# A change to a kernel

A Trainium2 kernel in raw Bass. Each change is traced through the code before it is run; then its result is given, and at the end why.

## The inputs

From the reference program:

~~~python
kernel_name = 'mk_xattn_seq_d4_seqx_r8_01e98c'
~~~

The reference program's inputs, by name, type and shape:

~~~text
x: float32 [16, 128, 256]
ctx_1024: float32 [16, 128, 128]
pos_1xS: int32 [1, 128]
mask_BxS_ik0: int32 [16, 128]
mask_BxS2_bk0: bool [16, 128]
L0_xattn_W_mem: float32 [256, 128]
L0_xattn_W_gate: float32 [256, 512]
L0_xattn_b_gate: float32 [256]
L0_xattn_norm_w: float32 [256]
L1_xattn_ln_in_w: float32 [256]
L1_xattn_ln_post_attn_w: float32 [256]
L1_xattn_ln_post_cross_w: float32 [256]
L1_xattn_v_qkv: float32 [256, 768]
L1_xattn_l_qkv: float32 [256, 768]
L1_xattn_v_dense: float32 [256, 256]
L1_xattn_l_dense: float32 [256, 256]
L1_xattn_cq_w: float32 [256, 128]
L1_xattn_ckv_w: float32 [128, 256]
L1_xattn_cdense_w: float32 [128, 256]
L1_xattn_v_gate: float32 [256, 688]
L1_xattn_v_up: float32 [256, 688]
L1_xattn_v_down: float32 [688, 256]
L1_xattn_l_gate: float32 [256, 688]
L1_xattn_l_up: float32 [256, 688]
L1_xattn_l_down: float32 [688, 256]
L2_xattn_ln_q_g: float32 [256]
L2_xattn_ln_q_b: float32 [256]
L2_xattn_Wq: float32 [256, 1024]
L2_xattn_Wkv: float32 [128, 2048]
L2_xattn_Wo: float32 [1024, 256]
L2_xattn_attn_gate: float32 [1]
L2_xattn_ln_ff_g: float32 [256]
L2_xattn_ln_ff_b: float32 [256]
L2_xattn_W1: float32 [256, 1024]
L2_xattn_W2: float32 [1024, 256]
L2_xattn_ff_gate: float32 [1]
L3_xattn_ln_q_g: float32 [256]
L3_xattn_ln_q_b: float32 [256]
L3_xattn_Wq: float32 [256, 1024]
L3_xattn_Wkv: float32 [128, 2048]
L3_xattn_Wo: float32 [1024, 256]
L3_xattn_attn_gate: float32 [1]
L3_xattn_ln_ff_g: float32 [256]
L3_xattn_ln_ff_b: float32 [256]
L3_xattn_W1: float32 [256, 1024]
L3_xattn_W2: float32 [1024, 256]
L3_xattn_ff_gate: float32 [1]
~~~

## The kernel

This version passes the check below. Parts that the changes do not touch are left out, as marked.

~~~python
from contextlib import ExitStack
import numpy as np
import concourse.bass as bass
from concourse import mybir
F32 = mybir.dt.float32
BF16 = mybir.dt.bfloat16
I32 = mybir.dt.int32
U8 = mybir.dt.uint8
ALU = mybir.AluOpType
ACT = mybir.ActivationFunctionType
AX_X = mybir.AxisListType.X
P = 128
B = 16
D = 256
DC = D // P
ROWS = 2
UNITS = 2
ITERS = B // (ROWS * UNITS)
TOK = ROWS * P
BANKS = 8
BANK = 512
HEADS = 16
QUAD = 4
GROUPS = HEADS // QUAD
HD1 = D // HEADS
# ... lines 26 to 29 left out
EXPERTS = 2
# ... lines 31 to 38 left out
P_RING = 4
PT_RING = 2
SKEW_T = 2
SKEW_O = 3
def layout(parts):
    table, at = {}, 0
    for name, chunks, width in parts:
# ... lines 46 to 59 left out
A_, B_ = range(UNITS)
def here(*steps):
    return [(s, 0) for s in steps]
def ahead(*steps):
    return [(s, 1) for s in steps]
def attention(streams):
    groups = [(kind, u, b, g) for kind, u in streams for b in range(ROWS) for g in range(GROUPS)]
    slots = []
    for i in range(len(groups) + SKEW_O):
        slot = []
        if i < len(groups):
            slot += here(("scores",) + groups[i])
        if 0 <= i - SKEW_T < len(groups):
            slot += here(("turn",) + groups[i - SKEW_T])
        if 0 <= i - SKEW_O < len(groups):
            slot += here(("values",) + groups[i - SKEW_O])
        slots.append(slot)
    return slots
def weave(slots, *sides):
    filled = [list(slot) for slot in slots]
# ... lines 80 to 91 stand in the diff
    return ([("nT", u)] + [("k2", u, j) for j in range(IC // 2)]
            + [("v2", u, b, j) for b in range(ROWS) for j in range(2)] + [("q2", u, j) for j in range(IC // 2)])
def pre_ff2(u):
    return [("nT", u)]
def steps_memory(norms, pre):
    second = [[(k, u) for k in ("mixT", "gate0", "out0", "end")] for u in range(UNITS)]
# ... lines 98 to 117 stand in the diff
    h = len(hidden(A_))
    return weave([here(s) for s in hidden(A_) + hidden(B_) + [("down", A_), ("down", B_)]],
                 (here(*pre_mlp1(B_)), 0, h - 4),
                 (ahead(*norms), h, h + 2),
                 (ahead(*pre), 2 * h, 2 * h + 1),
                 (here(("end", A_)), 2 * h + 1, 2 * h + 1),
                 (here(("end", B_)), 2 * h + 1, 2 * h + 1))
def steps_attn2(norms, pre):
    def tail(u):
        return [("oT2", u, b, j) for b in range(ROWS) for j in range(2)] + [("wo", u), ("end", u)]
    n = ROWS * GROUPS
    return weave(attention([("media", A_), ("media", B_)]),
                 (here(*pre_attn2(B_)), 0, n - 2),
                 (here(*tail(A_)), n + SKEW_O, n + SKEW_O + 2),
                 (ahead(*norms), n, n + 1),
                 (ahead(*pre), n + SKEW_O + 2, 2 * n + SKEW_O - 1),
                 (here(*tail(B_)), 2 * n + SKEW_O - 1, 2 * n + SKEW_O - 1))
def steps_ff2(norms, pre):
    def hidden(u):
        return [("w1", u, j) for j in range(F2C // 2)]
    h = F2C // 2
    return weave([here(s) for s in hidden(A_) + hidden(B_) + [("w2", A_), ("w2", B_)]],
                 (here(*pre_ff2(B_)), 0, 0),
# ... lines 141 to 171 stand in the diff
        self.of_kind, self.place = {}, {}
        for s in self.prologue + self.own:
            n = self.of_kind.get(s[0], 0)
            self.place[s] = n
            self.of_kind[s[0]] = n + 1
        self.base = dict(before)
        self.after = {k: before.get(k, 0) + ITERS * self.of_kind.get(k, 0) for k in {*before, *self.of_kind}}
        jobs = [s for s, _ in body if "mm" in EVENTS[s[0]]]
        self.bank = {s: i % BANKS for i, s in enumerate(jobs)}
    def count(self, step, event, it):
        kind = step[0]
        before = PRIME.get((kind, event), 0) + self.base.get(kind, 0)
        return it * self.of_kind[kind] + (before + self.place[step] + 1)
# ... lines 185 to 189 left out
for _i in range(len(PLAN)):
    PHASES.append(Phase(_i, PHASES[-1].after if PHASES else {}))
def between(ph):
    if ph is PHASES[0]:
        return [(ph, 0, s) for s in ph.norms + ph.pre]
    old = PHASES[ph.index - 1] if ph else PHASES[-1]
    return [(ph, 0, s) if early else (old, ITERS - 1, s)
            for s, early in (old.weave(ph.norms, ph.pre) if ph else old.weave([], []))]
# ... lines 198 to 205 stand in the diff
        def sb(name, shape, dt=F32):
            return ctx.enter_context(nc.sbuf_tensor(name, shape, dt))
        sems = {}
        for kind, events in EVENTS.items():
            for e in events:
                sems[kind, e] = ctx.enter_context(nc.semaphore(f"{kind}_{e}"))
        def sem(name):
            return ctx.enter_context(nc.semaphore(name))
# ... lines 214 to 216 left out
        x_in = [sem(f"x_in{u}") for u in range(UNITS)]
        xT_in = [sem(f"xT_in{u}") for u in range(UNITS)]
        ctx_in = [sem(f"ctx_in{u}") for u in range(UNITS)]
# ... lines 220 to 230 left out
        ctxT = [sb(f"ctxT{u}", [P, TOK]) for u in range(UNITS)]
        xn = [sb(f"xn{u}", [P, ROWS, EXPERTS, D]) for u in range(UNITS)]
        xT = [sb(f"xT{u}", [P, EXPERTS, DC, TOK]) for u in range(UNITS)]
        hT = [sb(f"hT{u}", [P, EXPERTS * F1C * TOK]) for u in range(UNITS)]
# ... lines 235 to 240 left out
        rinv = sb("rinv", [P, 2, QUAD])
        rsum0 = sb("rsum0", [P, UNITS, ROWS])
        rinv0 = sb("rinv0", [P, UNITS, ROWS])
        stats = sb("stats", [P, UNITS, ROWS, 6])
        aggr = sb("aggr", [P, UNITS, ROWS, 2])
        ms = sb("ms", [P, UNITS, 4, ROWS])
        rstd = sb("rstd", [P, UNITS, ROWS, EXPERTS])
        vm_here = sb("vm_here", [P, UNITS, ROWS, EXPERTS])
        minus_half = sb("minus_half", [P, ROWS])
        eps = sb("eps", [P, 2, ROWS])
# ... lines 251 to 254 left out
        head_rows = sb("head_rows", [P, 8 + HEADS])
        rope_tab = sb("rope_tab", [P, 2 * HD1])
        rope = sb("rope", [P, 2, HD1])
# ... lines 258 to 262 left out
        vm = sb("vm", [P, B, EXPERTS])
        media = p_ring[2][0:1, :].bitcast(U8)
        media16 = sb("media16", [1, B, P], BF16)
        ones16 = sb("ones16", [1, P], BF16)
        pos_i = pT_ring[0][:, 0:P].bitcast(I32)
        pos_f = pT_ring[1][:, 0:2 * P].rearrange("p (a t) -> p a t", a=2)
        pos_hot = p_ring[0][:, 0:P]
        token = sb("token", [P, 1])
# ... lines 271 to 277 stand in the diff
        def weight(buf, table, name):
            at, chunks, width = table[name]
            return buf[:, at:at + chunks * width].rearrange("p (c n) -> p c n", c=chunks)
        def head_width(kind):
            return {"self": HD1, "cross": HDC, "media": HD2}[kind]
        def v_view(kind, u):
            w = head_width(kind) + 1
            at = ROWS * HEADS * (HD1 + 1) if kind == "cross" else 0
            return v[u][:, at:at + ROWS * HEADS * w].rearrange("p (b h w) -> p b h w", b=ROWS, h=HEADS)
        class View:
            pass
        views = []
        for u in range(UNITS):
            w = View()
            h = hT[u]
# ... lines 293 to 295 left out
            w.coT = h[:, 1792:2048]
# ... lines 297 to 300 left out
            w.k_flat = h[:, 512:1024]
            w.ck_flat = h[:, 2048:2304]
            w.k1 = kbd[u][:, :].rearrange("p (b h t) -> p b h t", b=ROWS, h=HEADS)
# ... lines 304 to 321 left out
        def wait(eng, ph, it, step, event, back=0):
            eng.wait_ge(sems[step[0], event], ph.count(step, event, it - back))
# ... lines 324 to 327 left out
        def run(eng, stages, ready=None):
# ... lines 329 to 348 left out
        def _(sp):
            for dst, src in ((rope_tab, "rope_tab"), (token, "token"), (pos_i, "pos"), (tt, "tt"), (media, "media"),
                             (gates, "gates"), (ident, "ident"), (causal, "causal"), (head_rows, "head_rows"),
                             (vec, "vec"), (rows0, "rows0")):
                sp.dma_start(dst[:, :] if len(dst.shape) == 2 else dst[:, :, :], dram[src]).then_inc(consts_in, 16)
            sp.dma_start(w_ff[:, 0:W0_COLS], dram["w0"]).then_inc(weights_ff, 16)
            sp.dma_start(w_att[:, 0:W1A_COLS], dram["w1a"]).then_inc(weights_att, 16)
            for (kind, event), n in PRIME.items():
                if n:
                    sp.sem_inc(sems[kind, event], n)
            sp.sem_inc(primed, 1)
            def load_ctx(ph, it, u, reader):
                wait(sp, ph, it, reader, "mm", back=1)
                sp.dma_start(ctxT[u][:, :].rearrange("p (b t) -> p b t", b=ROWS),
                             dram["ctxT"][:, rows(it, u), :]).then_inc(ctx_in[u], 16)
            def ended(ph):
                wait(sp, ph, ITERS - 1, ("end", B_), "done")
            for ph in PHASES:
                if ph.index == 0:
                    with sp.Fori(0, ITERS) as it:
                        for u in range(UNITS):
                            wait(sp, ph, it, ("gate0", u), "mm", back=1)
# ... lines 371 to 373 left out
                            wait(sp, ph, it, ("out0", u), "fused", back=1)
                            sp.dma_start(views[u].x0, dram["x"][:, rows(it, u), :]).then_inc(x_in[u], 16)
                if ph.index == 1:
                    for u in range(UNITS):
                        wait(sp, PHASES[0], ITERS - 1, ("mem", u), "mm")
# ... lines 379 to 401 left out
                if ph.index == 6:
                    with sp.Fori(0, ITERS) as it:
                        for u in range(UNITS):
                            wait(sp, ph, it, ("end", u), "done")
                            sp.dma_start(out[:, rows(it, u), :], x_all[:, rows(it, u), :]).then_inc(out_done, 16)
            sp.wait_ge(out_done, 16 * ITERS * UNITS)
        @block.tensor
        def _(pe):
            def mm(dst, lhsT, rhs, first, last):
                return pe.matmul(dst, lhsT, rhs, start=first, stop=last)
            def done(ins, s):
                ins.then_inc(sems[s[0], "mm"], 1)
            def turn(s, dst_of, blocks):
# ... lines 415 to 425 left out
            def mem(ph, it, s, bank):
# ... lines 427 to 431 left out
            def score0(ph, it, s, bank):
# ... lines 433 to 435 left out
                wait(pe, ph, it, ("memT", u), "copied")
# ... lines 437 to 441 left out
            def turn0(ph, it, s, bank):
                wait(pe, ph, it, ("score0", s[1]), "exp")
                turn(s, ph.bank[s], [p_ring[s[1]][:, b * P:(b + 1) * P] for b in range(ROWS)])
            def mix0(ph, it, s, bank):
                u = s[1]
                wait(pe, ph, it, ("turn0", u), "copied")
                wait(pe, ph, it, ("mem", u), "copied")
                for b in range(ROWS):
                    t = mm(bank[:, b * D:(b + 1) * D], pT_ring[u][:, b * P:(b + 1) * P], views[u].mem[:, b, :], True, True)
                done(t, s)
            def mixT(ph, it, s, bank):
                u = s[1]
                wait(pe, ph, it, ("mix0", u), "normed")
                turn(s, ph.bank[s], [views[u].mix[:, b, c * P:(c + 1) * P] for b in range(ROWS) for c in range(DC)])
            def gate0(ph, it, s, bank):
                u = s[1]
                wg = weight(w_ff, W0, "gate")
                wait(pe, ph, it, ("mixT", u), "copied")
                for b in range(ROWS):
                    for c in range(2 * DC):
                        lhsT = views[u].xT0[:, c, b * P:(b + 1) * P] if c < DC else views[u].mixT[:, b, c - DC, :]
                        t = mm(bank[:, b * D:(b + 1) * D], lhsT, wg[:, c, :], c == 0, c == 2 * DC - 1)
# ... lines 464 to 470 stand in the diff
                wait(pe, ph, it, ("xvT", u), "copied")
                wait(pe, ph, it, ("xlT", u), "copied")
                for e in range(EXPERTS):
                    for c in range(DC):
                        t = mm(bank[:, :], xT[u][:, e, c, b * P:(b + 1) * P],
                               weight(w_att, W1A, f"qkv{e}")[:, c, 0:2 * D], e + c == 0, e + c == 2)
                done(t, s)
            def v1(ph, it, s, bank):
# ... lines 479 to 485 left out
            def qkT(ph, it, s, bank):
                u, at = s[1], 0 if s[0] == "qT" else D
                wait(pe, ph, it, ("qk", u, ROWS - 1), "sum")
                turn(s, ph.bank[s], [qk_of(u, b)[:, at + c * P:at + (c + 1) * P] for b in range(ROWS) for c in range(DC)])
            def scores(ph, it, s, bank):
                kind, u, b, g = s[1:]
                w = views[u]
# ... lines 493 to 504 stand in the diff
                    wait(pe, ph, it, ("k2", u, g), "copied")
                    settle(pe, "tensor")
                    mm(bank[:, :], ones16[0:1, :], media16[0:1, row(it, u, b), :].broadcast_to([1, QUAD, P]), True, False)
                    for m in (2 * g, 2 * g + 1):
                        half = (m % 2) * 2 * P
                        t = mm(bank[:, half:half + 2 * P], w.qT2[:, m, b * P:(b + 1) * P], w.k2[:, m, b, :, :],
                               False, m % 2 == 1)
                done(t, s)
            def turn_p(ph, it, s, bank):
                wait(pe, ph, it, ("scores",) + s[1:], "exp")
                turn(s, ph.bank[s], [p_ring[ph.place[s] % P_RING][:, j * P:(j + 1) * P] for j in range(QUAD)])
            def values(ph, it, s, bank):
                kind, u, b, g = s[1:]
                wait(pe, ph, it, ("turn",) + s[1:], "copied")
                if (b, g) == (0, 0):
                    wait(pe, ph, it, {"self": ("v1", u), "cross": ("cv", u), "media": ("v2", u, ROWS - 1, 1)}[kind], "copied")
                w = head_width(kind) + 1
                for j in range(QUAD):
                    t = mm(bank[:, j * w:(j + 1) * w], pT_ring[ph.place[s] % PT_RING][:, j * P:(j + 1) * P],
                           v_view(kind, u)[:, b, g * QUAD + j, :], True, True)
                done(t, s)
            def maskedT(ph, it, s, bank):
                u, b = s[1:]
                wait(pe, ph, it, s, "masked")
                turn(s, ph.bank[s], [xn[u][:, b, e, c * P:(c + 1) * P] for e in range(EXPERTS) for c in range(DC)])
            def dense(ph, it, s, bank):
                u = s[1]
                for b in range(ROWS):
                    wait(pe, ph, it, ("maskedT", u, b), "copied")
                    for e in range(EXPERTS):
                        for c in range(DC):
                            t = mm(bank[:, b * D:(b + 1) * D], views[u].oT1[:, b, e, c, :],
                                   weight(w_att, W1A, f"dense{e}")[:, c, :], e + c == 0, e + c == 2)
# ... lines 538 to 544 stand in the diff
                wait(pe, ph, it, ("nT", u), "copied")
                for c in range(DC):
                    t = mm(bank[:, 0:TOK], weight(w_att, W1A, "cq")[:, c, :], xT[u][:, 0, c, :], c == 0, c == DC - 1)
                done(t, s)
            def ctx_here(ph, it, u):
                pe.wait_ge(ctx_in[u], it * 16 + 16 * (CTX_BEFORE[ph.index] + 1))
            def ck(ph, it, s, bank):
                u = s[1]
                ctx_here(ph, it, u)
                done(mm(bank[:, 0:TOK], weight(w_att, W1A, "ckv")[:, 0, 0:P], ctxT[u][:, :], True, True), s)
            def cv(ph, it, s, bank):
# ... lines 556 to 560 left out
            def coT(ph, it, s, bank):
                u = s[1]
                wait(pe, ph, it, ("values", "cross", u, ROWS - 1, GROUPS - 1), "normed")
                turn(s, ph.bank[s], [o[u][:, 1536 + b * P:1536 + (b + 1) * P] for b in range(ROWS)])
            def cdense(ph, it, s, bank):
                u = s[1]
                wait(pe, ph, it, ("coT", u), "copied")
                for b in range(ROWS):
                    t = mm(bank[:, b * D:(b + 1) * D], views[u].coT[:, b * P:(b + 1) * P],
                           weight(w_att, W1A, "cdense")[:, 0, :], True, True)
                done(t, s)
            def hidden1(ph, it, s, bank):
                u, e, j = s[1:]
                wait(pe, ph, it, ("xvT" if e == 0 else "xlT", u), "copied")
# ... lines 575 to 590 left out
            def q2(ph, it, s, bank):
                u, j = s[1:]
                wait(pe, ph, it, ("nT", u), "copied")
# ... lines 594 to 608 left out
            def v2(ph, it, s, bank):
# ... lines 610 to 613 left out
            def oT2(ph, it, s, bank):
                u, b, j = s[1:]
                wait(pe, ph, it, ("values", "media", u, b, GROUPS - 1), "normed")
                turn(s, ph.bank[s], [o[u][:, b * INNER + m * P:b * INNER + (m + 1) * P] for m in range(4 * j, 4 * j + 4)])
            def wo(ph, it, s, bank):
                u = s[1]
                wait(pe, ph, it, ("oT2", u, ROWS - 1, 1), "copied")
# ... lines 621 to 625 left out
            def w1(ph, it, s, bank):
                u, j = s[1:]
                wait(pe, ph, it, ("nT", u), "copied")
# ... lines 629 to 642 left out
            stages = dict(memT=memT, mem=mem, score0=score0, turn0=turn0, mix0=mix0, mixT=mixT, gate0=gate0,
                          xvT=expertT, xlT=expertT, qk=qk, v1=v1, qT=qkT, kT=qkT, scores=scores, turn=turn_p,
                          values=values, maskedT=maskedT, dense=dense, nT=nT, cq=cq, ck=ck, cv=cv, coT=coT,
                          cdense=cdense, gate1=hidden1, up1=hidden1, down=down, q2=q2, k2=k2, v2=v2, oT2=oT2,
# ... lines 647 to 649 left out
            pe.matmul(ps[0][:, 0:2 * HD1], pos_hot, rope_tab[:], start=True, stop=True).then_inc(setup_pe, 1)
# ... lines 651 to 653 left out
            def job(ph, it, s):
                k = ph.bank[s]
                if k in holder:
# ... lines 657 to 659 left out
                    wait(pe, p, when, held, EMPTIED[held[0]])
# ... lines 661 to 664 left out
            def apart(ph, it, s):
                if s not in ph.bank:
                    return
                if s in ph.prologue and it == 0 and s == [t for t in ph.prologue if t in ph.bank][0]:
                    if ph.index in ATT_LOADS:
                        pe.wait_ge(weights_att, 16 * ATT_LOADS[ph.index])
                        pe.wait_ge(zeroed, 1 if ph.index == 1 else 2)
                    else:
                        pe.wait_ge(weights_ff, 16 * FF_LOADS[ph.index])
                job(ph, it, s)
            for ph in PHASES:
                for p, when, s in between(ph):
                    apart(p, when, s)
                for k, (p, when, s) in holder.items():
# ... lines 679 to 682 left out
                    wait(pe, p, when, s, EMPTIED[s[0]])
# ... lines 684 to 693 left out
        def _(dve):
            def done(ins, s, event):
                ins.then_inc(sems[s[0], event], 1)
            def copy(ph, it, s, dst, src):
                wait(dve, ph, it, s, "mm")
                done(dve.tensor_copy(dst, src), s, "copied")
            def mem(ph, it, s, bank):
                copy(ph, it, s, views[s[1]].mem, bank[:, :].rearrange("p (b d) -> p b d", b=ROWS))
            def score0(ph, it, s, bank):
# ... lines 703 to 706 left out
            def mix0(ph, it, s, bank):
                u = s[1]
                wait(dve, ph, it, ("score0", u), "exp")
                done(dve.reciprocal(rinv0[:, u, :], rsum0[:, u, :]), s, "rinv")
                wait(dve, ph, it, s, "mm")
                wait(dve, ph, it, s, "rinv")
                done(dve.tensor_tensor(views[u].mix, bank[:, :].rearrange("p (b d) -> p b d", b=ROWS),
                                       rinv0[:, u, :].unsqueeze(2).broadcast_to([P, ROWS, D]), ALU.mult), s, "normed")
            def gate0(ph, it, s, bank):
                wait(dve, ph, it, s, "mm")
# ... lines 717 to 723 stand in the diff
                done(t, s, "stats")
                wait(dve, ph, it, s, "stats")
                settle(dve, "vector")
                for b in range(ROWS):
                    t = dve.bn_aggr(aggr[:, u, b, :], stats[:, u, b, :])
                done(t, s, "aggr")
            def out0(ph, it, s, bank):
                u = s[1]
                w = views[u]
                wait(dve, ph, it, s, "tanh")
                done(dve.scalar_tensor_tensor(out=w.z, in0=w.z, scalar=1.0, in1=w.mix, op0=ALU.add, op1=ALU.mult),
                     s, "gated")
                wait(dve, ph, it, s, "gated")
                dve.wait_ge(x_in[u], it * 16 + 16)
                done(dve.scalar_tensor_tensor(out=w.fused, in0=w.z, scalar=0.5, in1=w.x0, op0=ALU.mult, op1=ALU.add),
                     s, "fused")
# ... lines 740 to 766 stand in the diff
                                              ALU.subtract, ALU.mult)
                done(t, s, "xn")
            def qk(ph, it, s, bank):
                u, b = s[1:]
                r = rot_of(u, b)
                wait(dve, ph, it, s, "mm")
                heads = bank[:, :].rearrange("p (h d) -> p h d", d=HD1)
                half = HD1 // 2
                by_cos = r[0][:, :].rearrange("p (h d) -> p h d", d=HD1)
                by_sin = r[1][:, :].rearrange("p (h d) -> p h d", d=HD1)
                n = 2 * HEADS
                dve.tensor_tensor(by_cos, heads, rope[:, 0:1, :].broadcast_to([P, n, HD1]), ALU.mult)
                dve.tensor_tensor(by_sin[:, :, 0:half], heads[:, :, half:HD1],
                                  rope[:, 1:2, 0:half].broadcast_to([P, n, half]), ALU.mult)
                done(dve.tensor_tensor(by_sin[:, :, half:HD1], heads[:, :, 0:half],
                                       rope[:, 1:2, half:HD1].broadcast_to([P, n, half]), ALU.mult), s, "halves")
            def scores(ph, it, s, bank):
# ... lines 784 to 786 left out
            def turn(ph, it, s, bank):
                copy(ph, it, s, pT_ring[ph.place[s] % PT_RING][:, :], bank[:, :])
            def values(ph, it, s, bank):
                kind, u, b, g = s[1:]
# ... lines 791 to 795 left out
                wait(dve, ph, it, s, "rinv")
# ... lines 797 to 799 left out
            def dense(ph, it, s, bank):
# ... lines 801 to 803 left out
                done(dve.tensor_tensor(x_u, bank[:, :].rearrange("p (b d) -> p b d", b=ROWS), x_u, ALU.add), s, "added")
# ... lines 805 to 810 left out
            def k2(ph, it, s, bank):
                u, j = s[1:]
                wait(dve, ph, it, s, "mm")
                for h in range(2):
                    part = slice(h * HD2, (h + 1) * HD2)
                    t = dve.tensor_copy(views[u].k2[part, 2 * j:2 * j + 2, :, h, :],
                                        bank[part, :].rearrange("p (m b t) -> p m b t", m=2, b=ROWS))
                done(t, s, "copied")
            def end(ph, it, s, bank):
                u = s[1]
                x_u = x_all[:, rows(it, u), :]
                if ph.index == 0:
                    wait(dve, ph, it, ("out0", u), "rstd")
                    for b in range(ROWS):
                        t = dve.scalar_tensor_tensor(out=x_all[:, row(it, u, b), :], in0=views[u].fused[:, b:b + 1, :],
                                                     scalar=rstd[:, u, b, 0:1], in1=rows0[:, 1:2, :],
                                                     op0=ALU.mult, op1=ALU.mult)
                    return done(t, s, "done")
                job = final(ph, u)
                wait(dve, ph, it, job, "mm")
                r = ps[ph.bank[job]][:, :].rearrange("p (b d) -> p b d", b=ROWS)
                if ph.layer == 1:
                    t = dve.tensor_tensor(x_u, r, x_u, ALU.add)
                else:
                    n = {("wo", 2): 0, ("w2", 2): 1, ("wo", 3): 2, ("w2", 3): 3}[job[0], ph.layer]
# ... lines 836 to 843 stand in the diff
            dve.wait_ge(setup_v, 1)
            dve.tensor_scalar(pos_f[:, 1, :], pos_f[:, 0, :], 0.0, float(P), ALU.is_lt, ALU.mult).then_inc(setup_v, 1)
            dve.wait_ge(setup_v, 2)
            dve.tensor_tensor(pos_f[:, 0, :], pos_f[:, 0, :], pos_f[:, 1, :], ALU.add).then_inc(setup_v, 1)
            dve.wait_ge(setup_v, 3)
            dve.tensor_scalar(pos_f[:, 1, :], pos_f[:, 0, :], 0.0, float(P - 1), ALU.max, ALU.min).then_inc(setup_v, 1)
            dve.wait_ge(setup_v, 4)
# ... lines 851 to 854 left out
            dve.tensor_tensor(vm[:, :, 0], vm[:, :, 0], vm[:, :, 1], ALU.mult).then_inc(setup_v, 1)
            dve.wait_ge(setup_v, 8)
            dve.tensor_scalar(vm[:, :, 1], vm[:, :, 0], -1.0, 1.0, ALU.mult, ALU.add).then_inc(setup_v, 1)
            dve.tensor_scalar(media16[:, :, :], media[:, :].rearrange("p (b t) -> p b t", b=B), 0.0, MASKED,
                              ALU.is_equal, ALU.mult).then_inc(setup_v, 1)
# ... lines 860 to 863 left out
            dve.memset(eps[:, 0, :], EPS_RMS).then_inc(setup_v, 1)
            dve.memset(eps[:, 1, :], EPS_LN).then_inc(setup_v, 1)
            dve.wait_ge(setup_pe, 1)
            dve.tensor_copy(rope[:, :, :], ps[0][:, 0:2 * HD1].rearrange("p (a d) -> p a d", a=2)).then_inc(setup_v, 1)
# ... lines 868 to 870 left out
            def ready(ph):
                if ph.index in (1, 3):
                    dve.wait_ge(zeroed, 1 if ph.index == 1 else 2)
            run(dve, stages, ready)
        @block.scalar
        def _(act):
            def done(ins, s, event):
                ins.then_inc(sems[s[0], event], 1)
# ... lines 879 to 883 left out
            def score0(ph, it, s, bank):
# ... lines 885 to 894 left out
            def out0(ph, it, s, bank):
                w = views[s[1]]
                wait(act, ph, it, ("gate0", s[1]), "biased")
                done(act.activation(w.z, w.z, ACT.Tanh, scale=0.5), s, "tanh")
            def expertT(ph, it, s, bank):
                u, e = s[1], 0 if s[0] == "xvT" else 1
                at = VEC["self_w" if ph.index == 1 else "mlp_w"]
                wait(act, ph, it, s, "mm")
                for c in range(DC):
                    t = act.activation(xT[u][:, e, c, :], bank[:, c * TOK:(c + 1) * TOK], ACT.Copy,
                                       scale=vec[:, at + c:at + c + 1])
                done(t, s, "copied")
            def v1(ph, it, s, bank):
                copy(ph, it, s, v_view("self", s[1])[:, :, :, 0:HD1],
                     bank[:, :].rearrange("p (b h d) -> p b h d", b=ROWS, h=HEADS))
            def qT(ph, it, s, bank):
                copy(ph, it, s, views[s[1]].qT1, bank[:, :].rearrange("p (b c t) -> p b c t", b=ROWS, c=DC), HD1 ** -0.5)
            def scores(ph, it, s, bank):
                i = ph.place[s]
                wait(act, ph, it, s, "max")
                before, back = ph.earlier(("turn",) + s[1:], P_RING)
                wait(act, ph, it, before, "copied", back)
                for j in range(QUAD):
                    part = slice(j * P, (j + 1) * P)
                    t = act.activation(p_ring[i % P_RING][:, part], bank[:, part], ACT.Exp,
# ... lines 920 to 929 stand in the diff
                copy(ph, it, s, views[u].oT1[:, b, :, :, :],
                     bank[:, :].rearrange("p (e c t) -> p e c t", e=EXPERTS, c=DC))
            def nT(ph, it, s, bank):
                u = s[1]
                wait(act, ph, it, s, "mm")
                for c in range(DC):
                    if ph.index == 1:
                        at = VEC["cross_w"] + c
                        t = act.activation(xT[u][:, 0, c, :], bank[:, c * TOK:(c + 1) * TOK], ACT.Copy,
                                           scale=vec[:, at:at + 1])
                    else:
                        name = "q" if ph.index in (3, 5) else "ff"
                        g, a = (VEC[f"{name}_{x}{ph.layer}"] + c for x in "gb")
                        t = act.activation(xT[u][:, 0, c, :], bank[:, c * TOK:(c + 1) * TOK], ACT.Identity,
                                           scale=vec[:, g:g + 1], bias=vec[:, a:a + 1])
                done(t, s, "copied")
            def cq(ph, it, s, bank):
                copy(ph, it, s, views[s[1]].cqT, bank[:, 0:TOK], HDC ** -0.5)
            def cv(ph, it, s, bank):
                copy(ph, it, s, v_view("cross", s[1])[:, :, :, 0:HDC],
                     bank[:, 0:TOK].rearrange("p (b h d) -> p b h d", b=ROWS, h=HEADS))
            def coT(ph, it, s, bank):
                copy(ph, it, s, views[s[1]].coT, bank[:, 0:TOK])
            def gate1(ph, it, s, bank):
                before, back = ph.earlier(s, 2)
                wait(act, ph, it, ("up1",) + before[1:], "h", back)
# ... lines 956 to 960 left out
            def v2(ph, it, s, bank):
# ... lines 962 to 964 left out
            def oT2(ph, it, s, bank):
                u, b, j = s[1:]
                copy(ph, it, s, views[u].oT2[:, 4 * j:4 * j + 4, b * P:(b + 1) * P],
                     bank[:, :].rearrange("p (m t) -> p m t", m=4))
            def w1(ph, it, s, bank):
                u, j = s[1:]
                copy(ph, it, s, views[u].h2[:, 2 * j:2 * j + 2, :], bank[:, :].rearrange("p (f t) -> p f t", f=2),
                     event="gelu", func=ACT.Gelu)
            stages = dict(memT=memT, score0=score0, turn0=turn0, mixT=mixT, out0=out0, xvT=expertT, xlT=expertT,
                          v1=v1, qT=qT, kT=kT, ck=ck, scores=scores, maskedT=maskedT, nT=nT, cq=cq, cv=cv, coT=coT, gate1=gate1,
                          q2=q2, v2=v2, oT2=oT2, w1=w1)
            act.wait_ge(consts_in, 16 * 11)
            act.activation(tgates[:, :], gates[:, :], ACT.Tanh).then_inc(setup_a, 1)
            act.wait_ge(primed, 1)
            def ready(ph):
                if ph.index in (1, 3):
                    act.wait_ge(zeroed, 1 if ph.index == 1 else 2)
            run(act, stages, ready)
        @block.gpsimd
        def _(pool):
# ... lines 985 to 993 stand in the diff
                    done(pool.tensor_tensor(ms[:, u, 0, :], mean, mean, ALU.mult), s, "square")
                    wait(pool, ph, it, s, "square")
                    done(pool.tensor_tensor(ms[:, u, 1, :], ms[:, u, 0, :], var, ALU.add), s, "mean")
                    wait(pool, ph, it, s, "mean")
                    var = ms[:, u, 1, :]
                done(pool.tensor_tensor(ms[:, u, 2, :], var, eps[:, 0 if rms else 1, :], ALU.add), s, "eps")
                if experts:
                    pool.tensor_copy(vm_here[:, u, :, :], vm[:, rows(it, u), :])
                wait(pool, ph, it, s, "eps")
                r = ms[:, u, 3, :] if experts else rstd[:, u, :, 0]
                done(pool.tensor_tensor(r, ms[:, u, 2, :], minus_half[:, :], ALU.pow), s, "pow" if experts else "rstd")
                if experts:
                    wait(pool, ph, it, s, "pow")
                    done(pool.tensor_tensor(rstd[:, u, :, :], ms[:, u, 3, :].unsqueeze(2).broadcast_to([P, ROWS, EXPERTS]),
                                            vm_here[:, u, :, :], ALU.mult), s, "rstd")
            def qk(ph, it, s, bank):
                u, b = s[1:]
                wait(pool, ph, it, s, "halves")
                done(pool.tensor_tensor(qk_of(u, b), *rot_of(u, b), ALU.add), s, "sum")
            def maskedT(ph, it, s, bank):
                u, b = s[1:]
                wait(pool, ph, it, ("values", "self", u, b, GROUPS - 1), "normed")
                done(pool.tensor_tensor(xn[u][:, b, :, :],
# ... lines 1017 to 1041 stand in the diff
                if ph.index == 0:
                    for u in range(UNITS):
                        for kind in ("self", "cross"):
                            t = pool.memset(v_view(kind, u)[:, :, :, head_width(kind)], 1.0)
                    t.then_inc(zeroed, 1)
                if ph.index == 3:
                    wait(pool, PHASES[1], ITERS - 1, ("end", B_), "done")
                    for u in range(UNITS):
# ... lines 1050 to 1052 left out
            run(pool, stages, ready)
# ... lines 1054 to 1061 left out
def kernel(**inputs):
    import concourse.bacc as bacc
    from concourse.bass_utils import run_bass_kernel_spmd
    a = {k: np.asarray(v) for k, v in inputs.items()}
# ... lines 1066 to 1114 left out
~~~

## The check

Each version is built for the chip and then run in the instruction-level simulator with its race detector on. The run must end, and the outputs must be finite and agree with the reference within bounds. A version can fail by a data race, a semaphore race, a deadlock, NaN or inf, wrong values, a read of memory that it has not written, or a refusal by the build. The simulator fills memory that was never written with NaN and refuses most reads of bytes that still belong to an earlier tile. The race detector takes semaphore waits and drains, with what follows from them, as order. Queue order serves between TensorE's matmuls and transposes, except in the row-tile case below; on another engine it does not order a compute instruction's write after an earlier compute instruction's read, whatever the distance. It also counts as data races, when nothing orders them, two engines on one PSUM bank and 32-partition quadrant, reads included; two matmuls from different row tiles of one tiling mode into one bank and quadrant; and two Pool instructions in which different Q7 cores both read or both write the same 16 partitions, the cores being counted from each operand's start partition. A wait on an engine's compute instruction covers its earlier compute instructions. Most reads of SBUF or PSUM bytes last written under another tensor's name are refused, padding included.

## Change 1, to the kernel above

~~~diff
--- before.py
+++ after.py
@@ -80,12 +80,15 @@
     for steps, first, last in sides:
         n = last - first + 1
         for i, s in enumerate(steps):
-            filled[first + i * n // len(steps)].append(s)
+            if s[0]:
+                filled[first + i * n // len(steps)].append(s)
     return [s for slot in filled for s in slot]
 def pre_memory(u):
     return [(k, u) for k in ("memT", "mem", "score0", "turn0", "mix0")]
 def pre_self(u):
-    return [("xvT", u), ("xlT", u), ("qk", u, 0), ("qk", u, 1), ("v1", u), ("kT", u), ("qT", u)]
+    return [("xvT", u), ("xlT", u), ("qk", u, 0), ("qk", u, 1), ("kT", u), ("v1", u), ("qT", u)] + spreads("self", u)
+def spreads(kind, u):
+    return [("spread", kind, u, b, half) for b in range(ROWS) for half in range(2)]
 def pre_mlp1(u):
     return [("xvT", u), ("xlT", u)]
 def pre_attn2(u):
@@ -98,20 +101,22 @@
     return (weave([here(s) for s in second[A_]], (here(*pre_memory(B_)), 0, 3))
             + weave([here(s) for s in second[B_]], (ahead(*norms), 0, 0), (ahead(*pre), 0, 3)))
 def steps_self(norms, pre):
-    def mid(u):
-        return [("maskedT", u, 0), ("maskedT", u, 1), ("dense", u), ("norm_cross", u), ("ck", u), ("cv", u),
-                ("nT", u), ("cq", u)]
-    def tail(u):
-        return [("coT", u), ("cdense", u), ("end", u)]
     n = ROWS * GROUPS
+    sides = []
+    for u in range(UNITS):
+        keys = spreads("cross", u)
+        for slot, steps in ((0, [("ck", u), ("cv", u), keys[0]]), (1, [keys[1], ("maskedT", u, 0)]), (2, keys[2:3]),
+                            (3, [("maskedT", u, 1), keys[3]]), (4, [("dense", u), ("norm", "cross", u)]),
+                            (5, [("scale", "cross", u)]), (6, [("nT", u)]), (7, [("cq", u)])):
+            sides.append((here(*steps), (u + 1) * n + slot, (u + 1) * n + slot))
+    pre_b = pre_self(B_)
     return weave(attention([("self", A_), ("self", B_), ("cross", A_), ("cross", B_)]),
-                 (here(*pre_self(B_)), 0, n - 2),
-                 (here(*mid(A_)), n + SKEW_O, 2 * n - 2),
-                 (here(*mid(B_)), 2 * n + SKEW_O, 3 * n - 2),
-                 (here(*tail(A_)), 3 * n + SKEW_O, 3 * n + SKEW_O + 2),
-                 (ahead(*norms), 3 * n, 3 * n + 1),
-                 (ahead(*pre), 3 * n + SKEW_O + 2, 4 * n + SKEW_O - 1),
-                 (here(*tail(B_)), 4 * n + SKEW_O - 1, 4 * n + SKEW_O - 1))
+                 (here(*pre_b), 0, 6),
+                 *sides,
+                 (ahead(*norms), 3 * n - 3, 3 * n),
+                 (ahead(*pre), 3 * n, 4 * n),
+                 (here(("coT", A_), ("cdense", A_), ("end", A_)), 3 * n + SKEW_O, 3 * n + SKEW_O + 1),
+                 (here(("coT", B_), ("cdense", B_), ("end", B_)), 4 * n + SKEW_O - 1, 4 * n + SKEW_O - 1))
 def steps_mlp1(norms, pre):
     def hidden(u):
         return [(k, u, e, j) for e in range(EXPERTS) for j in range(F1C // 2) for k in ("gate1", "up1")]
@@ -141,31 +146,30 @@
                  (ahead(*norms), 1, h - 1),
                  (ahead(*pre), 2 * h - 1, 2 * h + 1),
                  (here(("end", A_), ("end", B_)), 2 * h + 1, 2 * h + 1))
-PLAN = [(0, steps_memory, None, pre_memory), (1, steps_self, "norm_self", pre_self),
-        (1, steps_mlp1, "norm_mlp", pre_mlp1), (2, steps_attn2, "norm_q", pre_attn2),
-        (2, steps_ff2, "norm_ff", pre_ff2), (3, steps_attn2, "norm_q", pre_attn2), (3, steps_ff2, "norm_ff", pre_ff2)]
+PLAN = [(0, steps_memory, None, pre_memory), (1, steps_self, "self", pre_self),
+        (1, steps_mlp1, "mlp", pre_mlp1), (2, steps_attn2, "q", pre_attn2),
+        (2, steps_ff2, "ff", pre_ff2), (3, steps_attn2, "q", pre_attn2), (3, steps_ff2, "ff", pre_ff2)]
 EVENTS = {
     "memT": "mm copied", "mem": "mm copied", "score0": "mm max exp", "turn0": "mm copied",
     "mix0": "mm rinv normed", "mixT": "mm copied", "gate0": "mm biased",
     "out0": "tanh gated fused stats aggr square mean eps rstd",
-    "norm_self": "stats aggr square mean eps pow rstd xn", "norm_mlp": "stats aggr square mean eps pow rstd xn",
-    "norm_cross": "stats aggr square mean eps rstd xn", "norm_q": "stats aggr eps rstd xn",
-    "norm_ff": "stats aggr eps rstd xn",
+    "norm": "stats aggr square mean eps pow rstd", "scale": "xn", "spread": "done",
     "xvT": "mm copied", "xlT": "mm copied", "qk": "mm halves sum", "v1": "mm copied", "qT": "mm copied",
-    "kT": "mm flat copied", "scores": "mm max exp", "turn": "mm copied", "values": "mm rinv normed",
-    "maskedT": "masked mm copied", "dense": "mm added", "nT": "mm copied", "cq": "mm copied", "ck": "mm flat copied",
+    "kT": "mm flat", "scores": "mm max exp", "turn": "mm copied", "values": "mm rinv normed",
+    "maskedT": "masked mm copied", "dense": "mm added", "nT": "mm copied", "cq": "mm copied", "ck": "mm flat",
     "cv": "mm copied", "coT": "mm copied", "cdense": "mm", "gate1": "mm silu", "up1": "mm h",
     "down": "mm", "q2": "mm copied", "k2": "mm copied", "v2": "mm copied", "oT2": "mm copied",
     "wo": "mm", "w1": "mm gelu", "w2": "mm", "end": "done",
 }
 EVENTS = {kind: events.split() for kind, events in EVENTS.items()}
-EMPTIED = {k: e[-1] for k, e in EVENTS.items()} | {"qk": "halves", "kT": "flat", "ck": "flat"}
+EMPTIED = {k: e[-1] for k, e in EVENTS.items()} | {"qk": "halves"}
 LAST = {"cdense", "down", "wo", "w2"}
 class Phase:
     def __init__(self, index, before):
         self.index = index
         self.layer, self.weave, norm, pre = PLAN[index]
-        self.norms, self.pre = [(norm, u) for u in range(UNITS)] if norm else [], pre(A_)
+        self.norms = [(k, norm, u) for k in ("norm", "scale") for u in range(UNITS)] if norm else []
+        self.pre = pre(A_)
         body = self.body = self.weave(self.norms, self.pre)
         self.prologue = [s for s, early in body if early]
         self.own = [s for s, early in body if not early]
@@ -198,8 +202,7 @@
 PRIME = {(k, EMPTIED[k]): max(ph.of_kind.get(k, 0) for ph in PHASES) for k in EVENTS}
 for _k in LAST:
     del PRIME[_k, "mm"]
-for _k, _e in (("cv", "mm"), ("v2", "mm"), ("mem", "mm"), ("gate0", "mm"), ("out0", "fused"), ("kT", "copied"),
-               ("ck", "copied"), ("qk", "sum"), ("nT", "mm"), ("xlT", "mm")):
+for _k, _e in (("cv", "mm"), ("v2", "mm"), ("mem", "mm"), ("gate0", "mm"), ("out0", "fused"), ("qk", "sum"), ("nT", "mm"), ("xlT", "mm")):
     PRIME[_k, _e] = max(ph.of_kind.get(_k, 0) for ph in PHASES)
 def build(nc, dram, out):
     with ExitStack() as ctx:
@@ -271,7 +274,7 @@
         ps = [ctx.enter_context(nc.psum_tensor(f"bank{k}", [P, BANK], F32)) for k in range(BANKS)]
         silu = [o[i][:, 0:BANK] for i in range(2)]
         def rot_of(u, b):
-            both_ = (hT[u][:, 2048:3072], o[u][:, 1024:2048])[b]
+            both_ = (hT[u][:, 2048:3072], xn[u][:, :, :, :].rearrange("p b e d -> p (b e d)"))[b]
             return both_[:, 0:BANK], both_[:, BANK:2 * BANK]
         def qk_of(u, b):
             return o[u][:, b * BANK:(b + 1) * BANK]
@@ -464,7 +467,7 @@
                 done(t, s)
             def expertT(ph, it, s, bank):
                 u, e = s[1], 0 if s[0] == "xvT" else 1
-                wait(pe, ph, it, ("norm_self" if ph.index == 1 else "norm_mlp", u), "xn")
+                wait(pe, ph, it, ("scale", "self" if ph.index == 1 else "mlp", u), "xn")
                 turn(s, ph.bank[s], [xn[u][:, b, e, c * P:(c + 1) * P] for c in range(DC) for b in range(ROWS)])
             def qk(ph, it, s, bank):
                 u, b = s[1:]
@@ -493,12 +496,12 @@
                 heads = slice(g * QUAD, (g + 1) * QUAD)
                 if kind == "self":
                     wait(pe, ph, it, ("qT", u), "copied")
-                    wait(pe, ph, it, ("kT", u), "copied")
+                    wait(pe, ph, it, ("spread", kind, u, b, g // 2), "done")
                     mm(bank[:, :], ident16[:, :], causal16[:, :].unsqueeze(1).broadcast_to([P, QUAD, P]), True, False)
                     t = mm(bank[:, :], w.qT1[:, b, g // 2, :], w.k1[:, b, heads, :], False, True)
                 elif kind == "cross":
                     wait(pe, ph, it, ("cq", u), "copied")
-                    wait(pe, ph, it, ("ck", u), "copied")
+                    wait(pe, ph, it, ("spread", kind, u, b, g // 2), "done")
                     t = mm(bank[:, :], w.cqT[:, b * P:(b + 1) * P], w.k1[:, b, heads, :], True, True)
                 else:
                     wait(pe, ph, it, ("q2", u, g), "copied")
@@ -538,7 +541,7 @@
                 done(t, s)
             def nT(ph, it, s, bank):
                 u = s[1]
-                wait(pe, ph, it, ({1: "norm_cross", 3: "norm_q", 5: "norm_q", 4: "norm_ff", 6: "norm_ff"}[ph.index], u), "xn")
+                wait(pe, ph, it, ("scale", {1: "cross", 3: "q", 5: "q", 4: "ff", 6: "ff"}[ph.index], u), "xn")
                 turn(s, ph.bank[s], [xn[u][:, b, 0, c * P:(c + 1) * P] for c in range(DC) for b in range(ROWS)])
             def cq(ph, it, s, bank):
                 u = s[1]
@@ -717,7 +720,7 @@
                 done(dve.tensor_tensor(views[s[1]].z, bank[:, :].rearrange("p (b d) -> p b d", b=ROWS),
                                        rows0[:, 0:1, :].broadcast_to([P, ROWS, D]), ALU.add), s, "biased")
             def spread(ph, it, s, of):
-                u = s[1]
+                u = s[-1]
                 settle(dve, "vector")
                 for b in range(ROWS):
                     t = dve.bn_stats(stats[:, u, b, :], of(b))
@@ -740,27 +743,27 @@
                 wait(dve, ph, it, s, "fused")
                 spread(ph, it, s, lambda b: w.fused[:, b, :])
             def norm(ph, it, s, bank):
-                u = s[1]
-                if s[0] == "norm_cross":
+                which, u = s[1:]
+                if which == "cross":
                     wait(dve, ph, it, ("dense", u), "added")
                 else:
                     wait(dve, PHASES[ph.index - 1], it, ("end", u), "done")
                 spread(ph, it, s, lambda b: x_all[:, row(it, u, b), :])
-                wait(dve, ph, it, s, "rstd")
-                if s[0] == "norm_self":
-                    wait(dve, ph, it, ("nT", u), "mm", back=1)
-                elif s[0] == "norm_mlp":
+            def scale(ph, it, s, bank):
+                which, u = s[1:]
+                wait(dve, ph, it, ("norm", which, u), "rstd")
+                if which == "mlp":
                     wait(dve, ph, it, ("xlT", u), "mm", back=1)
-                elif s[0] == "norm_cross":
+                elif which == "cross":
                     wait(dve, ph, it, ("maskedT", u, ROWS - 1), "mm")
                 else:
                     wait(dve, ph, it, ("nT", u), "mm", back=1)
                 for b in range(ROWS):
                     x_b = x_all[:, row(it, u, b), :]
-                    if s[0] in ("norm_self", "norm_mlp"):
+                    if which in ("self", "mlp"):
                         for e in range(EXPERTS):
                             t = dve.tensor_scalar(xn[u][:, b, e:e + 1, :], x_b, rstd[:, u, b, e:e + 1], None, ALU.mult)
-                    elif s[0] == "norm_cross":
+                    elif which == "cross":
                         t = dve.tensor_scalar(xn[u][:, b, 0:1, :], x_b, rstd[:, u, b, 0:1], None, ALU.mult)
                     else:
                         t = dve.tensor_scalar(xn[u][:, b, 0:1, :], x_b, aggr[:, u, b, 0:1], rstd[:, u, b, 0:1],
@@ -836,8 +839,7 @@
                     t = dve.scalar_tensor_tensor(out=x_u, in0=r, scalar=tgates[:, n:n + 1], in1=x_u,
                                                  op0=ALU.mult, op1=ALU.add)
                 done(t, s, "done")
-            stages = dict(mem=mem, score0=score0, mix0=mix0, gate0=gate0, out0=out0, norm_self=norm, norm_cross=norm,
-                          norm_mlp=norm, norm_q=norm, norm_ff=norm, qk=qk, scores=scores, turn=turn,
+            stages = dict(mem=mem, score0=score0, mix0=mix0, gate0=gate0, out0=out0, norm=norm, scale=scale, qk=qk, scores=scores, turn=turn,
                           values=values, dense=dense, up1=up1, k2=k2, end=end)
             dve.wait_ge(consts_in, 16 * 11)
             dve.tensor_copy(pos_f[:, 0, :], pos_i[:, :]).then_inc(setup_v, 1)
@@ -920,10 +922,10 @@
                                        bias=nmax[:, i % P_RING, j:j + 1])
                 done(t, s, "exp")
             def kT(ph, it, s, bank):
-                wait(act, ph, it, s, "copied", back=1)
+                wait(act, ph, it, spreads("self", s[1])[-1], "done", back=1)
                 copy(ph, it, s, views[s[1]].k_flat, bank[:, :], event="flat")
             def ck(ph, it, s, bank):
-                wait(act, ph, it, s, "copied", back=1)
+                wait(act, ph, it, spreads("cross", s[1])[-1], "done", back=1)
                 copy(ph, it, s, views[s[1]].ck_flat, bank[:, 0:TOK], event="flat")
             def maskedT(ph, it, s, bank):
                 u, b = s[1:]
@@ -985,9 +987,9 @@
             def done(ins, s, event):
                 ins.then_inc(sems[s[0], event], 1)
             def to_rstd(ph, it, s, bank):
-                u = s[1]
-                rms = s[0] in ("out0", "norm_self", "norm_mlp", "norm_cross")
-                experts = s[0] in ("norm_self", "norm_mlp")
+                u = s[-1]
+                rms = ph.layer < 2
+                experts = "self" in s or "mlp" in s
                 mean, var = aggr[:, u, :, 0], aggr[:, u, :, 1]
                 wait(pool, ph, it, s, "aggr")
                 if rms:
@@ -1017,25 +1019,21 @@
                                         o[u][:, 1024 + b * D:1024 + (b + 1) * D].unsqueeze(1).broadcast_to([P, EXPERTS, D]),
                                         vm_here[:, u, b, :].unsqueeze(2).broadcast_to([P, EXPERTS, D]), ALU.mult),
                      s, "masked")
-            def spread_keys(ph, it, s, flat, per_chunk, rows_of):
-                u = s[1]
-                wait(pool, ph, it, s, "flat")
-                for b in range(ROWS):
-                    chunks = HEADS // per_chunk
-                    dst = views[u].k1[:, b, :, :].rearrange("p (c h) t -> p c h t", c=chunks)
-                    src = flat[:, b * chunks * P:(b + 1) * chunks * P].rearrange("p (c t) -> p c t", c=chunks)
-                    for c in range(chunks):
-                        t = pool.tensor_tensor(dst[:, c, :, :], src[:, c:c + 1, :].broadcast_to([P, per_chunk, P]),
-                                               rows_of.unsqueeze(2).broadcast_to([P, per_chunk, P]), ALU.mult)
-                done(t, s, "copied")
-            def kT(ph, it, s, bank):
-                wait(pool, ph, it, ("scores", "cross", s[1], ROWS - 1, GROUPS - 1), "exp", back=1)
-                spread_keys(ph, it, s, views[s[1]].k_flat, P // HD1, head_rows[:, 0:P // HD1])
-            def ck(ph, it, s, bank):
-                wait(pool, ph, it, ("scores", "self", s[1], ROWS - 1, GROUPS - 1), "exp")
-                spread_keys(ph, it, s, views[s[1]].ck_flat, HEADS, head_rows[:, 8:8 + HEADS])
-            stages = dict(kT=kT, ck=ck, out0=to_rstd, norm_self=to_rstd, norm_mlp=to_rstd, norm_cross=to_rstd, norm_q=to_rstd,
-                          norm_ff=to_rstd, qk=qk, maskedT=maskedT)
+            def spread_keys(ph, it, s, bank):
+                kind, u, b, half = s[1:]
+                w = views[u]
+                wait(pool, ph, it, ({"self": "kT", "cross": "ck"}[kind], u), "flat")
+                if (b, half) == (0, 0):
+                    other, back = ("cross", 1) if kind == "self" else ("self", 0)
+                    wait(pool, ph, it, ("scores", other, u, ROWS - 1, GROUPS - 1), "exp", back)
+                n = HEADS // 2
+                if kind == "self":
+                    src, rows_of = w.k_flat[:, (2 * b + half) * P:(2 * b + half + 1) * P], head_rows[:, 0:n]
+                else:
+                    src, rows_of = w.ck_flat[:, b * P:(b + 1) * P], head_rows[:, (half + 1) * n:(half + 2) * n]
+                done(pool.tensor_tensor(w.k1[:, b, half * n:(half + 1) * n, :], src.unsqueeze(1).broadcast_to([P, n, P]),
+                                        rows_of.unsqueeze(2).broadcast_to([P, n, P]), ALU.mult), s, "done")
+            stages = dict(spread=spread_keys, out0=to_rstd, norm=to_rstd, qk=qk, maskedT=maskedT)
             pool.wait_ge(setup_v, VECTOR_SETUP)
             pool.wait_ge(primed, 1)
             def ready(ph):
~~~

### Trace

Step 1. Hunks in order.
- `weave`: adds `if s[0]` before the append.
- `pre_self`: kT moves before v1, and four `("spread", "self", u, b, half)` steps are appended. `spreads` is new.
- `steps_self`: side steps get fixed slots; norms go to slots 3n-3..3n, pre to 3n..4n.
- `PLAN`, `EVENTS`, `EMPTIED`: five norm kinds become one kind `norm`, plus `scale` (xn) and `spread` (done). kT and ck lose "copied".
- `Phase.norms`: norm A, norm B, scale A, scale B.
- `PRIME`: loses kT and ck "copied".
- `rot_of(u, 1)`: moves from `o[u]` 1024:2048 to all of `xn[u]`.
- PE: expertT and nT wait on `scale`; self and cross scores wait on one spread each.
- DVE: `norm` is split into `norm` and `scale`; `u = s[-1]` in the statistics helper.
- ACT: kT and ck wait on the last spread, back=1.
- Pool: `to_rstd` picks rms and experts differently; key spreading becomes one instruction per (b, half).

Step 2. `weave`. Entries of `steps` are pairs (step, ahead), so `s[0]` is the step tuple, which is never empty here. Nothing is dropped.

Step 3. Slots in `steps_self`, with n = 2*4 = 8. For A: ck, cv and the first cross spread at 8, maskedT at 9 and 11, dense and norm cross at 12, scale cross at 13, nT at 14, cq at 15. B is 8 later: norm cross at 20, scale cross at 21, nT at 22. Norms for the next iteration: norm A at 21, norm B at 22, scale A at 23, scale B at 24. Cross scores of A start at 16, after cq at 15. pre_self(B) has 11 steps over slots 0 to 6, before self scores of B at 8. The placement is consistent.

Step 4. Does `rot_of(u, 1)` in `xn[u]` clash with the transposes that read xn? The width is 2*2*256 = 1024 columns, which fits the two 512 halves. PE `qk` waits for "xvT" and "xlT" "copied", so both transposes have finished before qk's "mm", and DVE waits for that "mm". The Pool read of the rotation ends at "sum". Pool's maskedT then writes xn, but first waits for `("values", "self", u, b, GROUPS - 1), "normed"`, which follows scores, which wait for qT "copied", and `qkT` waits for `("qk", u, ROWS - 1), "sum"`. This is ordered by waits, not by Pool's queue.

Step 5. Is k1 overwritten too early? The first self spread waits for the last cross scores "exp" with back=1; the first cross spread waits for the last self scores "exp" of the same trip. In slots: self scores of A end at slot 7 and the cross spread is at 8; cross scores of A end at 23 and the next self spreads come from 24. Columns: self reads `k_flat` chunk 2b+half, at most chunk 3 of 512 columns; cross reads `head_rows` 8:16 and 16:24 of 24. Output and inputs are [128, 8, 128] in SBUF on Pool, which is legal. The waits close it.

Step 6. `vm_here` and `rstd` under the split. norm self B at slot 22 rewrites `vm_here[B]`, read by maskedT B at 17 and 19. Pool first waits for "aggr" from DVE, and DVE has by then waited for dense B, whose PE matmuls wait for maskedT "copied". `rstd[u]` is read by scale cross on DVE before DVE issues the next statistics, so "aggr" covers those reads. No race here.

Step 7. Semaphore arithmetic of the merged kind. `count` returns `it * self.of_kind[kind] + (before + self.place[step] + 1)`, the same formula for every event of a kind. This holds only if each step of the kind that a wait's target counts increments the waited event once. Does `norm` do so? The Pool code has:
`done(pool.tensor_tensor(r, ms[:, u, 2, :], minus_half[:, :], ALU.pow), s, "pow" if experts else "rstd")`.
With `experts = "self" in s or "mlp" in s`, a `("norm", "cross", u)` step raises "rstd" but never "pow". Formerly norm_cross was its own kind without a "pow" event.

Step 8. Numbers in phase 1. The prologue holds norm self A (place 0) and B (place 1); own steps hold norm cross A (2) and B (3). So of_kind["norm"] = 4. The base is 0, since phase 0 has no norms. PRIME holds `("norm", "rstd")` through EMPTIED, but nothing for "pow".
- it = 0, self A: waits for pow >= 0 + 0 + 1 = 1; its own increment makes 1. Passes.
- it = 0, self B: waits for pow >= 2; value 2. Passes.
- cross A and B of it 0: no "pow" increment; value stays 2.
- it = 1, self A (run ahead in trip 0, slot 21): its increment makes 3, and `wait(pool, ph, it, s, "pow")` asks for 4 + 0 + 1 = 5.

Nothing else can raise it: B of it = 1 and the self norms of later trips are later on the same Pool queue, and the mlp norms are in phase 2, also later on Pool. The printed `wait` is `eng.wait_ge(sems[step[0], event], ph.count(...))` with no correction for "pow". Pool stops at 3 < 5 for ever.

Step 9. Who follows. DVE's scale self A of it = 1 waits for "rstd", which comes only after that Pool wait. PE's xvT waits for that scale, and Pool's remaining spreads for B and A are behind the stuck instruction. All engines run dry. ITERS = 16/4 = 4, so the trip is always reached. The middle and last trips would only widen the gap: it = 2 asks for 9.

Step 10. Other events of the kind. "square" and "mean" are raised by all four phase 1 norms (`rms = ph.layer < 2`), so they agree; layers 2 and 3 neither raise nor wait for them. "stats", "aggr", "eps" and "rstd" are raised by all. "pow" alone is short.

Step 11. Could something fail before this? Phase 0 keeps its out0 path: layer 0 gives rms true and experts false, as before. The xn rotation (step 4) and the k1 reuse (step 5) are ordered, and the new operands are legal, so no earlier refusal or race appears. The body of `run` is left out, but the waits counted here are printed ones.

Step 12. Weighing: the shortage of "pow" is certain on every schedule and is met in the first loop trip of phase 1, well before any output is stored. The forecast is a hang of Pool on the "pow" semaphore, with the other engines waiting behind it.

Verdict before the run: it deadlocks (chance of passing: 3 in 100).

### Result

The version deadlocked.

~~~text
DeadlockException: Deadlock detected!
simulate(): machine quiescent with 14 timeline(s) still parked — deadlock:
  Core 0: PL waits for an instruction of its own.
  The program has branches, so an instruction said to be still to come may never run.
  Core 0: PL is stuck at I-10142 (TensorTensor, kernel.py:1009): norm_pow (Sem130) is 3 and must be >= 5. PL I-10140 (TensorTensor, kernel.py:1006) adds 1 on each pass of its loop, and PL is stuck in that loop at I-10142; 5 more instructions would add to it.
  Core 0: DVE is stuck at I-6043 (EventSemaphore, just before kernel.py:765): norm_rstd (Sem131) is 8 and must be >= 9. PL I-10092 (TensorTensor, kernel.py:1006) adds 1 on each pass of its loop, and PL is stuck in that loop at I-10142; 25 more instructions would add to it.
  Core 0: SP is stuck at I-10470 (FusedRegOps, just before kernel.py:365): cv_mm (Sem166) is 4 and must be >= 5. PE I-816 (Matmult, kernel.py:414) adds 1 on each pass of its loop, and PE is stuck in that
~~~

## Trying a fix

Step 7 finds this fault and step 8 its numbers: `norm_pow` (Sem130) is 3 and must be >= 5, because the two cross norms of trip 0 never raise "pow". A repair must make every layer 1 norm raise it once; `to_rstd` is the one place that does.

~~~diff
--- before.py
+++ after.py
@@ -1003,8 +1003,11 @@
                     pool.tensor_copy(vm_here[:, u, :, :], vm[:, rows(it, u), :])
                 wait(pool, ph, it, s, "eps")
-                r = ms[:, u, 3, :] if experts else rstd[:, u, :, 0]
-                done(pool.tensor_tensor(r, ms[:, u, 2, :], minus_half[:, :], ALU.pow), s, "pow" if experts else "rstd")
+                r = ms[:, u, 3, :] if ph.layer == 1 else rstd[:, u, :, 0]
+                done(pool.tensor_tensor(r, ms[:, u, 2, :], minus_half[:, :], ALU.pow), s, "pow" if ph.layer == 1 else "rstd")
+                if ph.layer == 1:
+                    wait(pool, ph, it, s, "pow")
+                if ph.layer == 1 and not experts:
+                    done(pool.tensor_copy(rstd[:, u, :, 0], ms[:, u, 3, :]), s, "rstd")
                 if experts:
-                    wait(pool, ph, it, s, "pow")
                     done(pool.tensor_tensor(rstd[:, u, :, :], ms[:, u, 3, :].unsqueeze(2).broadcast_to([P, ROWS, EXPERTS]),
                                             vm_here[:, u, :, :], ALU.mult), s, "rstd")
~~~

Phase 1 now raises "pow" four times a trip, so self A of trip 1 reaches 5, and phase 2 starts from 16. Cross norms put the power in `ms[:, u, 3, :]` and copy it to `rstd` after the wait. Reuse of that slot is ordered by "rstd" to `scale` and then by "aggr". Phase 0 and layers 2 and 3 are unchanged. The main risk is a race in the new slot placement or a left-out view that the hang hid. Chance of passing: 82 in 100.

The patched version passed the check.

The pass confirms the count of "pow" and that the hang hid nothing else the check finds; it does not test the copy alone, and the patched version was not run on a chip. The patch cures the fault and keeps the whole change. It adds one Pool copy, behind one more wait, per cross norm. "must make every layer 1 norm raise it" is too strong: a separate kind for cross norms, in `EVENTS`, `steps_self`, the `stages` of DVE and Pool and the wait in `scale`, would by the code also serve.

## Why change 1 failed

The rule comes from the code: `it * self.of_kind[kind] + (before + self.place[step] + 1)` takes every step of a kind that it counts to raise the event waited on, once. Before the change the separate kinds protected these lines: `norm_cross` had no "pow" event and was not counted with `norm_self`.

By the code a chip would hang too (not run): the Trainium skill's "Debugging Trainium Hangs" names unsatisfiable semaphore waits as a cause.

The trace in hindsight. The trace's forecast was right, and steps 7 and 8 decided it.

Step 5 has one false number: "the next self spreads come from 24". The pre steps begin at 24; the four spreads are the eighth to eleventh of 11 steps over 9 slots, so they fall at 29 to 32. Its conclusion rests on the wait for the cross scores' "exp" and stands.

The run that deadlocked stopped in the first trip of phase 1 and so tested steps 4 to 6 on `xn`, `k1` and `vm_here` only in part. The patched version keeps those lines and passed the whole check, which bears their conclusions out in the simulator.

To carry over. When kinds of step are merged under one counted semaphore family, list for every event which steps of the merged kind raise it; if some do not and the event is waited on, compute the wait's target and the semaphore's value at the first wait whose target counts such a step, be it in the same trip, the next trip or a later phase.
